# A change to a kernel

A Trainium2 kernel in raw Bass. Each change is traced through the code before it is run; then its result is given, and at the end why.

## The inputs

From the reference program:

~~~python
kernel_name = 'mk_gps_d1_gnn_r8_d0a8af'
~~~

The reference program's inputs, by name, type and shape:

~~~text
x: float32 [6250, 256]
src: int32 [100000]
dst: int32 [100000]
edge_attr_18: float32 [100000, 18]
L0_gnn_Wqkv: float32 [256, 512]
L0_gnn_bqkv: float32 [512]
L0_gnn_Wk_rpe: float32 [18, 128]
L0_gnn_bk_rpe: float32 [128]
L0_gnn_Wq_rpe: float32 [18, 128]
L0_gnn_bq_rpe: float32 [128]
L0_mix_Wqkv: float32 [768, 256]
L0_mix_bqkv: float32 [768]
L0_mix_Wproj: float32 [256, 256]
L0_mix_bproj: float32 [256]
L0_mix_temperature: float32 [1, 8, 1, 1]
L0_ffn_Wr: float32 [256, 8]
L0_ffn_br: float32 [8]
L0_ffn_W1: float32 [8, 256, 256]
L0_ffn_b1: float32 [8, 256]
L0_ffn_g1: float32 [8, 256]
L0_ffn_be1: float32 [8, 256]
L0_ffn_m1: float32 [8, 256]
L0_ffn_v1: float32 [8, 256]
L0_ffn_W2: float32 [8, 256, 256]
L0_ffn_b2: float32 [8, 256]
L0_ffn_g2: float32 [8, 256]
L0_ffn_be2: float32 [8, 256]
L0_ffn_m2: float32 [8, 256]
L0_ffn_v2: float32 [8, 256]
L0_ffn_Wo: float32 [8, 256, 256]
L0_ffn_bo: float32 [8, 256]
~~~

## The kernel

This version passes the check below. Parts that the changes do not touch are left out, as marked.

~~~python
from contextlib import ExitStack
import numpy as np
import concourse.bass as bass
from concourse import mybir
F32 = mybir.dt.float32
BF16 = mybir.dt.bfloat16
I32 = mybir.dt.int32
F32R = mybir.dt.float32r
ALU = mybir.AluOpType
ACT = mybir.ActivationFunctionType
AX = mybir.AxisListType.X
ENG = mybir.EngineType
P = 128
N, D = 6250, 256
NB = 49
# ... lines 16 to 20 left out
CH = 8
STEPS = 104
SLOTS = CH * STEPS * P
REC = 32
# ... lines 25 to 31 left out
NE = 8
CB = 7
NEG = -1.0e38
MSCALE = float(MD) ** 0.25
C_ID, C_IOTA, C_BEFORE, C_AFTER = 0, 128, 256, 384
C_SEL = 512
C_P = C_SEL + 7 * 128
C_MASK = C_P + 1
C_TILE = C_MASK + NB
C_END = C_TILE + CH * STEPS
def constants():
# ... lines 43 to 50 left out
    for part in range(3):
        for dd in range(4):
            sel[part * MD + i, 0, dd * MD + i] = 1
            for j in range(4):
                sel[part * MD + (i + 4 * j + dd) % MD, 1 + j, dd * MD + i] = 1
        sel[part * MD + i, 5, i] = 1
        sel[part * MD + (i + 16) % MD, 6, i] = 1
        sel[part * MD + i, 6, MD + i] = 1
    sel[96, 5, MD:2 * MD + 1] = 1
    sel[96, 6, 2 * MD] = 1
    c[:, C_P] = r
# ... lines 62 to 69 left out
    def f32(self, *shape, dt=None):
        n = int(np.prod(shape))
        assert self.at + n <= self.end, (self.at, n, self.end)
        ap = self.arena[:, self.at:self.at + n]
        self.at += n
        if dt is not None:
            ap = ap.bitcast(dt)
        return split(ap, shape)
# ... lines 78 to 115 left out
def at_start(b, n):
    return isinstance(b, int) and b < n
def need(eng, sem, value):
    if isinstance(value, int) and value <= 0:
        return
    eng.wait_ge(sem, value)
# ... lines 122 to 125 left out
def one_hot_rows(k, dve, low, high, n):
    col = lambda row: k.cols[:, row, bass.ds(n * 8, 8)].rearrange("p (j o) -> p j o", o=1)
    dve.tensor_tensor(high, over(k.iota_b[:, 0:NB], (0, 8), (1, NB)), col(3).to_broadcast([P, 8, NB]), ALU.is_equal)
    return dve.tensor_tensor(low, over(k.iota_b, (0, 8), (1, P)), col(2).to_broadcast([P, 8, P]), ALU.is_equal)
def phase_setup(nc, k):
    w = Space(k.arena, k.WORK0, k.BIG2)
    lin, scol_i, tcol_i, half = (w.f32(ET, dt=I32) for _ in range(4))
    bias = w.f32(k.bias3.shape[1])
    rest, part2, part3 = w.f32(k.bias3.shape[1]), w.bf16(k.bias3.shape[1]), w.bf16(k.bias3.shape[1])
    kept = Space(k.arena, k.BIG2, k.MT0)
    slin, llin, k.blank = kept.f32(ET), kept.bf16(ET), kept.f32(BLANK, REC)
    with ExitStack() as ctx:
        s = sems(nc, k, "setup", "loaded low_row ints blanked stored consts bias parts moved")
# ... lines 139 to 142 left out
        def _(sp):
# ... lines 144 to 146 left out
            sp.dma_start(bias[0:1, 0:1280], k.node_bias).then_inc(s["bias"], 16)
            sp.dma_start(bias[0:1, 1280:], k.proj_bias).then_inc(s["bias"], 16)
            sp.dma_start(k.cst, k.consts).then_inc(s["consts"], 16)
# ... lines 150 to 154 left out
            sp.dma_start(k.row_lo.rearrange("(p c) -> p c", p=P), llin).then_inc(k.rows_stored, 16)
            sp.wait_ge(s["moved"], 32)
        @block.scalar
        def _(act):
            act.wait_ge(s["consts"], 16)
            act.copy(k.ident_b, k.cst[:, C_ID:C_ID + P])
            act.copy(k.iota_b, k.cst[:, C_IOTA:C_IOTA + P])
            act.copy(k.sel_b, split(k.cst[:, C_SEL:C_SEL + 7 * P], (7, P)))
        @block.vector
        def _(dve):
# ... lines 165 to 168 left out
            dve.wait_ge(s["bias"], 32)
            dve.tensor_copy(k.bias3[0:1, :], bias[0:1, :]).then_inc(s["parts"], 1)
            dve.wait_ge(s["parts"], 1)
            dve.tensor_tensor(rest[0:1, :], bias[0:1, :], k.bias3[0:1, :], ALU.subtract).then_inc(s["parts"], 1)
# ... lines 173 to 191 left out
def phase_nodes(nc, k):
# ... lines 193 to 204 left out
    with ExitStack() as ctx:
        s = sems(nc, k, "nodes", "passed weights set x_in0 x_in1 stats mean var root_v inv xn xT_ps xT proj gnn mixed "
                 "squared qpart v1 norm2 root_n clip recip factor normed split qT_ps qT "
# ... lines 208 to 213 left out
        def _(sp):
# ... lines 215 to 217 left out
            def default_records(first):
                sp.dma_start(k.records[bass.ds(first, BLANK * P), :].rearrange("(p r) f -> p r f", p=P),
# ... lines 220 to 245 left out
        def _(pe):
# ... lines 247 to 253 left out
            def project(b, u):
                pe.wait_ge(s["xT"], b + 1)
                need(pe, s["mixed"], 3 * b)
                for bank, wt, c0, n, at in ((1, wg, 0, 512, 0), (2, wm, 0, 512, 512), (3, wm, 512, 256, 1024)):
                    for c in range(2):
                        pe.matmul(ps[:, bank, 0:n], xT[:, u, c, :], wt[:, c, c0:c0 + n],
                                  start=(c == 0), stop=False)
                    mm = pe.matmul(ps[:, bank, 0:n], k.ones_b[0:3, :], k.bias3[0:3, at:at + n],
                                   start=False, stop=True)
                mm.then_inc(s["proj"], 1)
# ... lines 264 to 272 left out
            for b, u in blocks(pe):
# ... lines 274 to 278 left out
                if not at_start(b, 1):
                    histogram(b - 1, 1 - u)
                    project(b - 1, 1 - u)
                if not at_start(b, 2):
                    queries_T(b - 2, u)
            histogram(NB - 1, 0)
            project(NB - 1, 0)
# ... lines 286 to 288 left out
        def _(act):
# ... lines 290 to 296 left out
            def keep(b, u):
                act.wait_ge(s["proj"], b + 1)
# ... lines 299 to 302 left out
                act.activation(mix[:, u, 0:8], split(ps[:, 2, 0:D], (8, MD)), ACT.Copy,
                               scale=MSCALE).then_inc(s["mixed"], 1)
# ... lines 305 to 312 left out
            for b, u in blocks(act):
                act.wait_ge(s["xT_ps"], b + 1)
                need(act, s["proj"], b - 1)
# ... lines 316 to 318 left out
                if not at_start(b, 2):
                    root_of_norms(b - 2, u)
                if not at_start(b, 1):
                    keep(b - 1, 1 - u)
                if not at_start(b, 2):
# ... lines 324 to 329 left out
        def _(dve):
# ... lines 331 to 342 left out
            def layer_norm(b, u):
# ... lines 344 to 347 left out
                dve.tensor_scalar(xn[:, u, :], xb[:, u, :], stat[:, u, 6:7], stat[:, u, 10:11],
                                  ALU.subtract, ALU.mult).then_inc(s["xn"], 1)
            def attention_inputs(b, u):
                first = at_start(b, 2)
                q = k.qtab[:, bass.ds(b, 1)].rearrange("p o t d -> p (o t) d")
                dve.wait_ge(s["gnn"], b + 1)
                dve.tensor_scalar(qs[:, u, :], gnn[:, u, 0:P], GD ** -0.5, None, ALU.mult).then_inc(s["qpart"], 1)
                dve.wait_ge(s["mixed"], 3 * b + 3)
                if not first:
                    dve.wait_ge(w_out[u], 8 * (b - u))
                mask = k.cst[:, bass.ds(C_MASK + b, 1)]
                dve.tensor_scalar(v1[:, u, :, 1:33], mix[:, u, 16:24], mask, None, ALU.mult).then_inc(s["v1"], 1)
                dve.tensor_scalar(v1[:, u, :, 0:1], split(ones[:, 0:MH], (MH, 1)), mask, None,
                                  ALU.mult).then_inc(s["v1"], 1)
# ... lines 362 to 372 left out
                dve.reciprocal(nrm[:, u, 3], nrm[:, u, 2]).then_inc(s["recip"], 1)
                dve.wait_ge(s["qpart"], 5 * b + 4)
                dve.tensor_tensor(q[:, 2], rest[:, u, :], q[:, 1], ALU.subtract).then_inc(s["qpart"], 1)
                dve.wait_ge(s["recip"], b + 1)
                dve.scalar_tensor_tensor(nrm[:, u, 4], nrm[:, u, 3], MSCALE, factor, ALU.mult,
                                         ALU.mult).then_inc(s["factor"], 1)
                dve.wait_ge(s["factor"], b + 1)
                if not first:
                    dve.wait_ge(e_out[u], 8 * (b - u))
                fac = nrm[:, u, 4]
                dve.tensor_tensor(qn[:, u], mix[:, u, 0:8], over(fac, (1, 8), (0, MD)),
                                  ALU.mult).then_inc(s["normed"], 1)
                fk = nrm[:, u, 4, 8:16]
                dve.tensor_tensor(kext[:, u, :, 0:32], mix[:, u, 8:16], over(fk, (1, 8), (0, 32)),
                                  ALU.mult).then_inc(s["normed"], 1)
                dve.tensor_tensor(kext[:, u, :, 32:48], mix[:, u, 8:16, 0:16], over(fk, (1, 8), (0, 16)),
                                  ALU.mult).then_inc(s["normed"], 1)
# ... lines 390 to 406 left out
            for b, u in blocks(dve):
# ... lines 408 to 412 left out
                if not at_start(b, 2):
# ... lines 414 to 418 left out
def phase_kv_sums(nc, k):
# ... lines 420 to 425 left out
    with ExitStack() as ctx:
        s = sems(nc, k, "kv", "set in0 in1 pairs lin used summed copied turned")
# ... lines 428 to 438 left out
        def _(dve):
# ... lines 440 to 443 left out
            for b, u in blocks(dve):
                dve.wait_ge(arrived[u], 16 * (b - u) + 32)
                for half in (0, 1):
                    need(dve, s["used"], 2 * b + half - 1)
                    a = kext[:, u, 4 * half:4 * half + 4]
                    dve.tensor_tensor(over(kk[:, half], (PAIRS, 4), (MD, ND), (1, MD)),
                                      over(a, (48, 4), (0, ND), (1, MD)),
                                      over(a, (48, 4), (1, ND), (1, MD)), ALU.mult).then_inc(s["pairs"], 1)
        @block.tensor
        def _(pe):
# ... lines 454 to 459 left out
            for b, u in blocks(pe):
                for half in (0, 1):
                    pe.wait_ge(s["pairs"], 2 * b + half + 1)
                    pe.wait_ge(s["lin"], 2 * b + half + 1)
                    for j in range(4):
                        h = 4 * half + j
                        hp, side = h // 2, 64 * (h % 2)
                        pe.matmul(ps[side:side + 33, hp, :], v1[:, u, h, :], kk[:, half, j, 0:512],
                                  start=False, stop=False, skip_group_check=True)
                        mm = pe.matmul(ps[side:side + 33, 4, 65 * hp:65 * hp + 65], v1[:, u, h, :],
# ... lines 470 to 478 left out
        def _(act):
# ... lines 480 to 482 left out
                    need(act, s["used"], 2 * b + half - 1)
                    act.copy(over(kk[:, half, 0, 544:], (PAIRS, 4), (1, MD)),
                             kext[:, u, 4 * half:4 * half + 4, 0:32]).then_inc(s["lin"], 1)
            act.wait_ge(s["used"], 2 * NB)
            for side in (0, 64):
                r = slice(side, side + 33)
                for hp in range(4):
                    act.mul(sums[r, hp, 0:32], ps[r, hp, 0:32], 0.5)
                    act.copy(sums[r, hp, 32:512], ps[r, hp, 32:512])
                    act.mul(sums[r, hp, 512:544], ps[r, 4, 65 * hp:65 * hp + 32], 0.5)
                    act.mul(sums[r, hp, 544:576], ps[r, 4, 65 * hp + 32:65 * hp + 64], MSCALE ** 2)
                    last = act.mul(sums[r, hp, 576:577], ps[r, 4, 65 * hp + 64:65 * hp + 65], MSCALE ** 4)
            last.then_inc(s["copied"], 1)
            act.wait_ge(s["turned"], 1)
            for bank in range(5):
                for side in (0, 1):
                    src = split(ps[:, bank, :], (4, P))[:, :, 64 * side:64 * side + 33]
                    dst = k.mt[:, 4 * bank:4 * bank + 4, side, :]
                    act.copy(dst[:, :, 32 * side:32 * side + 32], src[:, :, 1:33])
                    act.copy(dst[:, :, 64 + 32 * side:96 + 32 * side], src[:, :, 0:1].to_broadcast([P, 4, 32]))
def phase_starts(nc, k):
    w = Space(k.arena, k.WORK0, k.COLS0)
    ones, one_b = w.f32(P), w.bf16(P)
    tot, count, tiles, ends, first = w.f32(NB), w.f32(NB, dt=I32), w.f32(NB), w.f32(NB), w.f32(NB)
    whole = w.f32(NB, dt=I32)
    end_col, after = w.f32(2), w.bf16(CH * STEPS)
    half = CH * STEPS // 2
    ps = k.ps
    with ExitStack() as ctx:
        s = sems(nc, k, "starts", "set sums turned col after blocks d")
        block = ctx.enter_context(nc.Block())
        @block.tensor
        def _(pe):
            pe.wait_ge(s["set"], 1)
            pe.matmul(ps[:, 1, 0:NB], ones, k.start, start=True, stop=True)
            pe.matmul(ps[:, 2, 0:NB], k.cst[:, C_AFTER:C_AFTER + P], k.start, start=True,
                      stop=True).then_inc(s["sums"], 1)
            pe.wait_ge(s["d"], 5)
            pe.transpose(ps[0:NB, 3, 0:P], ends, k.ident).then_inc(s["turned"], 1)
            pe.wait_ge(s["after"], 1)
            for c in range(2):
                mm = pe.matmul(ps[0:1, 4 + c, 0:half], one_b[0:NB, 0:1], after[0:NB, c * half:(c + 1) * half],
                               start=True, stop=True)
            mm.then_inc(s["blocks"], 1)
        @block.vector
        def _(dve):
            done = 0
            def then(ins):
                nonlocal done
                done += 1
                ins.then_inc(s["d"], 1)
                dve.wait_ge(s["d"], done)
            dve.memset(one_b, 1.0)
            dve.memset(ones, 1.0).then_inc(s["set"], 1)
            dve.wait_ge(s["sums"], 1)
            then(dve.tensor_scalar(tot, ps[:, 1, 0:NB], float(P - 1), None, ALU.add))
            then(dve.tensor_copy(count, tot))
            then(dve.tensor_scalar(whole, count, 7, None, ALU.arith_shift_right))
            then(dve.tensor_copy(tiles, whole))
            then(dve.tensor_tensor_scan(ends, ones[:, 0:NB], tiles, 0.0, ALU.mult, ALU.add))
            then(dve.tensor_tensor(first, ends, tiles, ALU.subtract))
            then(dve.scalar_tensor_tensor(k.start, first, float(P), ps[:, 2, 0:NB], ALU.mult, ALU.add))
            dve.wait_ge(s["turned"], 1)
            dve.tensor_copy(end_col[0:NB, 0:1], ps[0:NB, 3, 0:1]).then_inc(s["col"], 1)
            dve.wait_ge(s["col"], 1)
            dve.tensor_scalar(after[0:NB, :], k.cst[0:NB, C_TILE:C_END], end_col[0:NB, 0:1], None,
                              ALU.is_ge).then_inc(s["after"], 1)
            dve.wait_ge(s["blocks"], 1)
            for c in range(2):
                dve.tensor_scalar(k.blocks[0:1, c * half:(c + 1) * half], ps[0:1, 4 + c, 0:half], float(NB - 1),
                                  None, ALU.min)
def phase_mix_scatter(nc, k):
    w = Space(k.arena, k.WORK0, k.MT0)
    wp = w.f32(4, D)
    qT = w.bf16(2, 4, P)
    a_sb = w.f32(2, 2, 4 * P)
    qq = w.f32(2, 5, 4 * P)
    xb, y, yT, xo, rn = w.f32(2, D), w.f32(4, P), w.f32(4, P), w.f32(2, D), w.f32(4, P)
    row_s, row_lo = w.f32(2, 8 * P), w.bf16(2, 8 * P)
    low_T, low, high = w.f32(2, 8, P), w.bf16(2, 8, P), w.bf16(2, 8, NB)
# ... lines 563 to 569 stand in the diff
        s = sems(nc, k, "mix", "weights q_in0 q_in1 x_in0 x_in1 a_ps a4_ps b_ps a_sb a4_sb qq y y_sb recip yT "
# ... lines 571 to 577 stand in the diff
        block = ctx.enter_context(nc.Block())
        @block.sync
        def _(sp):
            sp.dma_start(wp[0:64], k.proj_w).then_inc(s["weights"], 16)
            sp.wait_ge(e["set"], 1)
            sp.wait_ge(k.rows_stored, 32)
            for b, u in blocks(sp):
# ... lines 585 to 590 stand in the diff
                                 ).then_inc(rows[half], 16)
                    need(sp, stored[2 * u + half], 64 * (b - u))
                    sp.dma_start(rec[:, 2 * u + half, :, 0:R_ONE], k.attr[:, bass.ds(n * 8, 8), :]
                                 ).then_inc(attr[2 * u + half], 16)
                    need(sp, s["qq"], 5 * n - 5)
                    sp.dma_start(qT[0:97, half],
                                 k.qT_rows[bass.ds(b * 97, 97), 512 * half:512 * half + 512].rearrange(
                                     "p (h n) -> p h n", h=4)).then_inc(q_in[half], 16)
                need(sp, s["xo"], b - 1)
# ... lines 600 to 605 stand in the diff
            pool.wait_ge(k.blanks_stored, 16 * (SLOTS // (BLANK * P)))
# ... lines 607 to 612 stand in the diff
                    pool.sem_inc(e["passed"])
                    for j in range(8):
                        pool.indirect_dma_start(out=k.records, out_offset=bass.IndirectOffsetOnAxis(
                            ap=slot[:, v, j:j + 1], axis=0), in_=rec[:, v, j, :], in_offset=None
# ... lines 617 to 622 stand in the diff
                n = (NB + 1 - u) // 2
                pool.wait_ge(out[u], 16 * n)
                pool.wait_ge(stored[2 * u], 128 * n)
                pool.wait_ge(stored[2 * u + 1], 128 * n)
        @block.tensor
        def _(pe):
            def sum_head(b, half, j):
                n = 2 * b + half
                if j == 0:
                    pe.wait_ge(s["qq"], 5 * n + 5)
                    if half == 0:
                        need(pe, s["y_sb"], b)
                hp, side = (4 * half + j) // 2, j % 2
                for g in range(5):
                    r = slice(0, P) if g < 4 else slice(0, 65)
                    mm = pe.matmul(ps[:, 4, hp * P:(hp + 1) * P], k.mt[r, 5 * hp + g, side, :],
                                   qq[r, half, g, j * P:(j + 1) * P], start=(g == 0 and side == 0),
                                   stop=(g == 4 and side == 1))
# ... lines 641 to 647 stand in the diff
                pe.matmul(ps[:, 5, 0:D], k.ones_b[0:3, :], k.bias3[0:3, 1280:], start=False,
                          stop=True).then_inc(s["proj"], 1)
            def count(n, u, part):
                for j in range(8):
                    c0, m = (j + 1, 7 - j) if part == 0 else (0, j + 1)
                    if m:
                        mm = pe.matmul(ps[:, 6, c0 * NB:(c0 + m) * NB], low[:, u, j, :],
                                       over(high[:, u, j, :], (0, m), (1, NB)), start=False, stop=False,
                                       skip_group_check=True)
                return mm
            def count_own(n, u):
                pe.wait_ge(e["hot"], n + 1)
                count(n, u, 0).then_inc(e["count"], 1)
# ... lines 661 to 666 stand in the diff
                                   start=True, stop=True)
                mm.then_inc(e["looked"], 1)
            pe.matmul(ps[:, 6, 0:8 * NB], k.ident, over(k.start, (0, 8), (1, NB)), start=True, stop=False,
                      skip_group_check=True)
            def first_factors(b, half):
                n = 2 * b + half
                q = qT[0:97, half].rearrange("p h n -> p (h n)")
                pe.wait_ge(q_in[half], 16 * (b + 1))
                need(pe, s["a_sb"], n)
                pe.matmul(ps[:, 0, :], k.sel_b[0:97, 0, :], q, start=True, stop=True).then_inc(s["a_ps"], 1)
                need(pe, s["a4_sb"], n)
                pe.matmul(ps[0:65, 1, :], k.sel_b[0:97, 5, 0:65], q, start=True,
                          stop=True).then_inc(s["a4_ps"], 1)
            pe.wait_ge(s["weights"], 16)
            first_factors(0, 0)
            for b, _ in blocks(pe):
                first = at_start(b, 1)
                for half in (0, 1):
                    n = 2 * b + half
                    q = qT[0:97, half].rearrange("p h n -> p (h n)")
                    for g in range(5):
                        m = 5 * half + g
                        need(pe, s["qq"], 10 * b + m - 1)
                        if g < 4:
                            pe.matmul(ps[:, 2 + m % 2, :], k.sel_b[0:97, 1 + g, :], q, start=True,
                                      stop=True).then_inc(s["b_ps"], 1)
                        else:
                            pe.matmul(ps[0:65, 2 + m % 2, :], k.sel_b[0:97, 6, 0:65], q, start=True,
                                      stop=True).then_inc(s["b_ps"], 1)
                        if g >= 1:
                            if half == 1:
                                sum_head(b, 0, g - 1)
                            elif not first:
                                sum_head(b - 1, 1, g - 1)
                        if g in (0, 2) and not (first and n == 0):
# ... lines 702 to 714 stand in the diff
                act.wait_ge(e["count"], n + 1)
                need(act, e["looked"], n - 1)
                act.copy(table[:, u], split(ps[:, 6, 0:8 * NB], (8, NB))).then_inc(e["table"], 1)
            def first_factors(n, half):
                act.wait_ge(s["a_ps"], n + 1)
                need(act, s["qq"], 5 * n - 5)
                act.copy(a_sb[:, half, 0], ps[:, 0, :]).then_inc(s["a_sb"], 1)
                act.wait_ge(s["a4_ps"], n + 1)
# ... lines 723 to 730 stand in the diff
                for half in (0, 1):
                    n = 2 * b + half
                    if not at_start(n, 1):
                        tables(n - 1, 1 - half)
                    if not (isinstance(b, int) and n == LAST):
# ... lines 736 to 741 stand in the diff
                             k.cols[:, 0:3, bass.ds(n * 8, 8)]).then_inc(e["fields"], 1)
            keep_sums(NB - 1)
            tables(LAST, 1)
        @block.vector
        def _(dve):
            def divide(b, part):
# ... lines 748 to 758 stand in the diff
                if not at_start(b, 2):
                    dve.wait_ge(out[u], 8 * (b - u))
                dve.tensor_tensor(xo[:, u, :], ps[:, 5, 0:D], xb[:, u, :], ALU.add).then_inc(s["xo"], 1)
            def one_hot(b, u, part):
# ... lines 763 to 772 stand in the diff
                    for j in range(4 * part - 8, 4 * part - 4):
                        last = dve.scalar_tensor_tensor(junk_e[:, j, :], row_s[:, u, j * P:(j + 1) * P],
                                                        k.cols[:, 1, bass.ds(n * 8 + j, 1)],
                                                        k.cst[:, C_BEFORE:C_BEFORE + P], ALU.is_equal, ALU.mult,
                                                        accum_out=before[:, u, j:j + 1])
                if part == 3:
                    last.then_inc(e["ranks"], 1)
            def slots(n, u, v, b):
                dve.wait_ge(e["looked"], n + 1)
                dve.tensor_tensor(junk_g, split(ps[:, 7, 0:8 * NB], (8, NB)), high[:, u], ALU.mult
                                  ).then_inc(e["summed"], 1)
                dve.wait_ge(e["summed"], n + 1)
                dve.tensor_reduce(rank[:, u, :], junk_g, AX, ALU.add).then_inc(e["ranked"], 1)
# ... lines 786 to 791 stand in the diff
            for b, u in blocks(dve):
                start = at_start(b, 1)
                for half in (0, 1):
                    n = 2 * b + half
                    dve.wait_ge(s["a_sb"], n + 1)
                    dve.wait_ge(s["a4_sb"], n + 1)
                    need(dve, s["y"], n - 1)
                    for g in range(5):
                        m = 5 * half + g
                        r = slice(0, P) if g < 4 else slice(0, 65)
                        dve.wait_ge(s["b_ps"], 10 * b + m + 1)
                        dve.tensor_tensor(qq[r, half, g], ps[r, 2 + m % 2, :], a_sb[r, half, int(g == 4)],
# ... lines 804 to 810 stand in the diff
                        elif half == 1:
                            slots(n - 1, 0, 2 * u, b)
                        elif not start:
                            slots(n - 1, 1, 3 - 2 * u, b - 1)
            add(NB - 2, 1)
            divide(NB - 1, 0)
            divide(NB - 1, 1)
            slots(LAST, 1, 1, NB - 1)
            add(NB - 1, 0)
def records_of(k, g):
    return k.records.rearrange("(c g e) f -> g e c f", c=CH, g=STEPS)[bass.ds(g, 1)].rearrange(
        "o e c f -> (o e) c f")
def blocks_of(nc, k, g, engine):
    return nc.values_load_multi_w_load_instructions(
        k.blocks[0:1, bass.ds(g * CH, CH)], engines=[engine], min_val=0, max_val=NB - 1,
        skip_runtime_bounds_check_because="phase_starts keeps them at most NB - 1")[1]
def phase_compat(nc, k):
    w = Space(k.arena, k.WORK0, k.BIG1)
    rec, kg = w.f32(4, CH, REC), w.f32(4, CH, P)
    t_int = w.f32(4, CH, dt=I32)
    hot, hot_T = w.bf16(2, CH, P), w.bf16(2, CH, P)
    rec_T = w.f32(2, 2, P)
    ks, prod = w.f32(2, 4, P), w.f32(2, 4, P)
    score, node = w.f32(4, CH, GH), w.f32(4, CH, GH)
    wr = w.f32(4, 2 * P)
    ps = k.ps
    with ExitStack() as ctx:
        s = sems(nc, k, "compat", "passed weights r_in0 r_in1 r_in2 r_in3 t k_in0 k_in1 k_in2 k_in3 hot hot_ps hot_T "
                 "rec_ps rec_T qk ks prod score node turned stored")
        r_in = (s["r_in0"], s["r_in1"], s["r_in2"], s["r_in3"])
        k_in = (s["k_in0"], s["k_in1"], s["k_in2"], s["k_in3"])
        block = ctx.enter_context(nc.Block())
        @block.sync
        def _(sp):
            sp.dma_start(wr, k.rpe_w).then_inc(s["weights"], 16)
            for g, v in fours(sp, STEPS):
                need(sp, s["rec_ps"], g - 3)
                need(sp, s["hot"], g - 3)
                need(sp, s["node"], g - 3)
                sp.dma_start(rec[:, v], records_of(k, g)).then_inc(r_in[v], 16)
        @block.gpsimd
        def _(pool):
            for g, v in fours(pool, STEPS):
                pool.wait_ge(s["t"], g + 1)
                need(pool, s["ks"], 2 * g - 6)
                pool.sem_inc(s["passed"])
                for c in range(CH):
                    pool.indirect_dma_start(out=kg[:, v, c, :], out_offset=None, in_=k.k_rows,
                                            in_offset=bass.IndirectOffsetOnAxis(ap=t_int[:, v, c:c + 1], axis=0)
                                            ).then_inc(k_in[v], 16)
        @block.tensor
        def _(pe):
            def products(g, v):
                u = v % 2
                blk = blocks_of(nc, k, g, ENG.PE)
                pe.wait_ge(s["rec_T"], g + 1)
                pe.wait_ge(s["hot_T"], g + 1)
                for half in (0, 1):
                    need(pe, s["prod"], 2 * g + half - 1)
                    for j in range(4):
                        c = 4 * half + j
                        bank, at = 2 + 2 * half + j // 2, (j % 2) * 2 * P
                        pe.matmul(ps[:, bank, at:at + 2 * P], rec_T[:, u, half, :], wr[:, j, :], start=True,
                                  stop=False, skip_group_check=True)
                        for part in range(3):
                            q = k.qtab[:, bass.ds(blk[c], 1), part, :].rearrange("p o d -> p (o d)")
                            mm = pe.matmul(ps[:, bank, at:at + P], hot_T[:, u, c, :], q, start=False,
                                           stop=(part == 2), skip_group_check=True)
                    mm.then_inc(s["qk"], 1)
            def turn(g, v):
                pe.wait_ge(s["score"], 2 * g + 2)
                pe.wait_ge(s["node"], g + 1)
                need(pe, s["stored"], g)
                pe.transpose(ps[:, 6, 0:P], score[:, v].rearrange("p c h -> p (c h)"), k.ident)
                pe.transpose(ps[:, 6, P:2 * P], node[:, v].rearrange("p c h -> p (c h)"),
                             k.ident).then_inc(s["turned"], 1)
            pe.wait_ge(s["weights"], 16)
            for g, v in fours(pe, STEPS):
                pe.wait_ge(r_in[v], 4 * (g - v) + 16)
                need(pe, s["rec_T"], g)
                for half in (0, 1):
                    mm = pe.transpose(ps[:, 1, half * P:(half + 1) * P],
                                      rec[:, v, 4 * half:4 * half + 4].rearrange("p c f -> p (c f)"), k.ident)
# ... lines 894 to 899 left out
                if not at_start(g, 1):
                    products(g - 1, (v - 1) % 4)
                if not at_start(g, 3):
# ... lines 903 to 907 left out
        def _(act):
# ... lines 909 to 912 left out
            for g, v in fours(act, STEPS):
# ... lines 914 to 920 left out
                act.copy(node[:, v], over(rec[:, v, 0, R_S:], (REC, CH), (0, GH))).then_inc(s["node"], 1)
                if not at_start(g, 3):
# ... lines 923 to 926 left out
        def _(dve):
            def scores(g, v):
                dve.wait_ge(k_in[v], 32 * (g - v) + 128)
                for half in (0, 1):
# ... lines 931 to 940 left out
                    dve.tensor_tensor(product, qk[:, :, :, 0:P], sum_, ALU.mult).then_inc(s["prod"], 1)
# ... lines 942 to 947 left out
            for g, v in fours(dve, STEPS):
                dve.wait_ge(r_in[v], 4 * (g - v) + 16)
                need(dve, k_in[v], 32 * (g - v))
                dve.tensor_copy(t_int[:, v, :], over(rec[:, v, 0, R_T:], (REC, CH))).then_inc(s["t"], 1)
                need(dve, s["hot_ps"], g - 1)
                for c in range(CH):
                    last = dve.tensor_scalar(hot[:, v % 2, c, :], k.iota_b, rec[:, v, c, R_LO:R_LO + 1], None,
                                             ALU.is_equal)
                last.then_inc(s["hot"], 1)
                if not at_start(g, 2):
# ... lines 958 to 960 left out
def phase_seg_max(nc, k):
# ... lines 962 to 966 left out
    with ExitStack() as ctx:
# ... lines 968 to 981 left out
        def _(dve):
# ... lines 983 to 991 left out
            then(dve.tensor_scalar(breaks[:, 1:L], breaks[:, 1:L], NEG, None, ALU.mult))
# ... lines 993 to 1001 left out
            first, last, fwd, bwd = (row[0:1, n] for n in range(4))
            from_left, from_right, apart, many, both = (carry[0:1, n] for n in range(5))
            then(dve.memset(carry[0:1], NEG))
            dve.tensor_tensor(apart[:, 1:CH], first[:, 1:CH], last[:, 0:CH - 1], ALU.not_equal)
            then(dve.tensor_tensor(many, first, last, ALU.not_equal))
            dve.tensor_scalar(apart[:, 1:CH], apart[:, 1:CH], NEG, None, ALU.mult)
            then(dve.tensor_scalar(many, many, NEG, None, ALU.mult))
            for c in range(1, CH):
                then(dve.tensor_tensor(both[:, c], from_left[:, c - 1], many[:, c - 1], ALU.add))
                then(dve.tensor_tensor(both[:, c], both[:, c], fwd[:, c - 1], ALU.max))
                then(dve.tensor_tensor(from_left[:, c], both[:, c], apart[:, c], ALU.add))
            for c in range(CH - 2, -1, -1):
                then(dve.tensor_tensor(both[:, c], from_right[:, c + 1], many[:, c + 1], ALU.add))
                then(dve.tensor_tensor(both[:, c], both[:, c], bwd[:, c + 1], ALU.max))
                then(dve.tensor_tensor(from_right[:, c], both[:, c], apart[:, c + 1], ALU.add))
# ... lines 1017 to 1023 left out
def phase_messages(nc, k):
    w = Space(k.arena, 0, k.BIG1)
    rec, vg = w.f32(4, CH, REC), w.f32(4, CH, D)
# ... lines 1027 to 1029 left out
    with ExitStack() as ctx:
# ... lines 1031 to 1036 left out
        def _(sp):
            for g, v in fours(sp, STEPS):
                need(sp, s["hot"], g - 3)
                sp.dma_start(rec[:, v], records_of(k, g)).then_inc(r_in[v], 16)
# ... lines 1041 to 1051 left out
        def _(act):
# ... lines 1053 to 1056 left out
            for g, v in fours(act, STEPS):
                need(act, s["ex_ps"], g - 1)
                act.activation(ex[:, v % 2, :], k.scores[:, bass.ds(g * P, P)], ACT.Exp).then_inc(s["ex"], 1)
                if not at_start(g, 1):
# ... lines 1061 to 1063 left out
        def _(pe):
# ... lines 1065 to 1072 left out
            for g, v in fours(pe, STEPS):
# ... lines 1074 to 1076 left out
                if not at_start(g, 2):
# ... lines 1078 to 1081 left out
        def _(dve):
# ... lines 1083 to 1088 left out
            def messages(g, v, c):
# ... lines 1090 to 1092 left out
                dve.tensor_tensor(split(msg[:, v % 2, c, 0:D], (GH, 16)), split(vg[:, v, c], (GH, 16)),
                                  over(msg[:, v % 2, c, D:], (1, GH), (0, 16)), ALU.mult).then_inc(s["msg"], 1)
            def both(g, v):
                blk = None if at_start(g, 1) else blocks_of(nc, k, g - 1, ENG.DVE)
# ... lines 1097 to 1103 left out
            for g, v in fours(dve, STEPS):
                dve.wait_ge(r_in[v], 4 * (g - v) + 16)
                need(dve, v_in[v], 32 * (g - v))
                dve.tensor_copy(t_int[:, v, :], over(rec[:, v, 0, R_T:], (REC, CH))).then_inc(s["t"], 1)
                dve.tensor_tensor(hot[:, v], over(k.iota_b, (0, CH), (1, P)), over(rec[:, v, 0, R_LO:], (REC, CH), (0, P)),
                                  ALU.is_equal).then_inc(s["hot"], 1)
                if not at_start(g, 2):
# ... lines 1111 to 1113 left out
def phase_norm2(nc, k):
    w = Space(k.arena, k.WORK0, k.BIG2)
    wr, bias, ones = w.f32(2, NE), w.f32(NE), w.f32(P)
# ... lines 1117 to 1119 left out
    with ExitStack() as ctx:
# ... lines 1121 to 1125 left out
        def _(sp):
            sp.dma_start(wr, k.route_w).then_inc(s["weights"], 16)
            sp.dma_start(bias[0:1, :], k.route_bias).then_inc(s["weights"], 16)
# ... lines 1129 to 1143 left out
        def _(pe):
            def logits(b, u):
# ... lines 1146 to 1149 left out
                pe.matmul(ps[0:NE, 1 + u, 0:P], bias[0:1, :], ones[0:1, :], start=False,
# ... lines 1151 to 1153 left out
            for b, u in blocks(pe):
# ... lines 1155 to 1159 left out
                if not at_start(b, 1):
# ... lines 1161 to 1163 left out
        def _(act):
# ... lines 1165 to 1171 left out
            for b, u in blocks(act):
# ... lines 1173 to 1178 left out
                if not at_start(b, 1):
# ... lines 1180 to 1182 left out
        def _(dve):
            def residual(b, u):
# ... lines 1185 to 1189 left out
                dve.tensor_tensor(split(g1[:, u, :], (GH, 16)), split(acc[:, 0:D], (GH, 16)),
                                  over(inv_den[:, u, :], (1, GH), (0, 16)), ALU.mult).then_inc(s["g1"], 1)
# ... lines 1192 to 1204 left out
            for b, u in blocks(dve):
# ... lines 1206 to 1211 left out
                dve.tensor_scalar(xn[:, u, :], x1[:, u, :], stat[:, u, 6:7], stat[:, u, 10:11],
                                  ALU.subtract, ALU.mult).then_inc(s["xn"], 1)
def phase_route(nc, k):
# ... lines 1215 to 1219 left out
    with ExitStack() as ctx:
# ... lines 1221 to 1255 left out
        def _(dve):
# ... lines 1257 to 1269 left out
            then(dve.tensor_tensor(k.gate, low, over(sinv, (1, NB), (0, NE)), ALU.mult))
# ... lines 1271 to 1275 left out
            for layer in (0, 1):
                bias, gain, shift, mean, _var = (k.bn_sb[:, 5 * layer + n, :] for n in range(5))
                then(dve.reciprocal(v[4], v[2 * layer]))
                then(dve.tensor_tensor(k.scale[:, layer, :], gain, v[4], ALU.mult))
                then(dve.tensor_tensor(v[5], bias, mean, ALU.subtract))
                then(dve.tensor_tensor(v[6], v[5], k.scale[:, layer, :], ALU.mult))
                then(dve.tensor_tensor(k.shift[:, layer, :], v[6], shift, ALU.add))
def phase_experts(nc, k):
# ... lines 1284 to 1290 left out
    with ExitStack() as ctx:
# ... lines 1292 to 1300 left out
        def _(sp):
# ... lines 1302 to 1305 left out
            for r in rounds(sp, ROUNDS):
# ... lines 1307 to 1314 left out
                if at_start(r, 1):
# ... lines 1316 to 1324 left out
        def _(pe):
            def three_passes(out, hi, lo, moving_hi, moving_lo):
                passes = [(hi, moving_hi), (hi, moving_lo), (lo, moving_hi)]
# ... lines 1328 to 1332 left out
            def hidden(r, e, layer):
                for ot in (0, 1):
                    m = 4 * e + 2 * layer + ot
                    need(pe, s["h"], 4 * NE * r + m - 1)
                    for half in (0, 1):
                        n = slice(half * HALF, (half + 1) * HALF)
                        unit = slice(ot * P, (ot + 1) * P)
                        hi, lo = (x_hi, x_lo) if layer == 0 else (h_hi[:, 0], h_lo[:, 0])
                        mm = three_passes(ps[:, 2 * (m % 2) + half, 0:HALF],
                                          lambda c: w_hi[:, layer, e, c, unit], lambda c: w_lo[:, layer, e, c, unit],
                                          lambda c: hi[:, c, n], lambda c: lo[:, c, n])
# ... lines 1344 to 1362 left out
            for r in rounds(pe, ROUNDS):
                first = isinstance(r, int)
                pe.wait_ge(s["x_lo"], r + 1)
                for e in range(NE):
                    if first:
# ... lines 1368 to 1371 left out
                    elif not first:
# ... lines 1373 to 1379 left out
        def _(act):
            for r in rounds(act, ROUNDS):
                for e in range(NE):
                    for layer in (0, 1):
                        for ot in (0, 1):
# ... lines 1385 to 1387 left out
                            act.activation(split(h[:, m % 2], (2, HALF)),
                                           ps[:, 2 * (m % 2):2 * (m % 2) + 2, 0:HALF], ACT.Relu,
                                           bias=k.shift[:, layer, 2 * e + ot:2 * e + ot + 1],
                                           scale=k.scale[:, layer, 2 * e + ot:2 * e + ot + 1]).then_inc(s["h"], 1)
        @block.vector
        def _(dve):
# ... lines 1394 to 1415 left out
            def add(r, e):
                for nb in range(CB):
# ... lines 1418 to 1421 left out
                    dve.scalar_tensor_tensor(y[:, nb, :], ps[:, 4 + (CB * e + nb) % 4, 0:D], gate, y[:, nb, :],
                                             ALU.mult, ALU.add).then_inc(s["y"], 1)
# ... lines 1424 to 1433 left out
            for r in inner_rounds(dve, ROUNDS):
                first = isinstance(r, int)
                for e in range(NE):
                    if at_start(r, 1) and e + 1 < NE:
                        weights(e + 1)
                    parts(r, e, 0)
                    if e == NE - 1 and not (first and r == ROUNDS - 1):
# ... lines 1441 to 1443 left out
                    elif not at_start(r, 1):
# ... lines 1445 to 1453 left out
def build(nc, x, src_lin, src_col, dst_col, attr, consts, gnn_w, mix_w, node_bias, temperature, proj_w, proj_bias,
# ... lines 1455 to 1462 left out
    k.row_s, k.row_lo = scratch("row_s", [EP]), scratch("row_lo", [EP], BF16)
    k.records = scratch("records", [SLOTS, REC])
# ... lines 1465 to 1469 left out
    with ExitStack() as ctx:
# ... lines 1471 to 1476 left out
        k.cst = c.f32(C_END + C_END % 2)[:, 0:C_END]
# ... lines 1478 to 1481 left out
        k.gate, k.scale, k.shift, k.bn_sb = c.f32(NB, NE), c.f32(2, 16), c.f32(2, 16), c.f32(10, 16)
        k.ident = k.cst[:, C_ID:C_ID + P]
# ... lines 1484 to 1514 left out
def layout(inputs):
# ... lines 1516 to 1526 left out
    one = np.concatenate([np.concatenate([a["L0_gnn_Wq_rpe"], a["L0_gnn_Wk_rpe"]], 1),
                          np.concatenate([row(a["L0_gnn_bq_rpe"]), row(a["L0_gnn_bk_rpe"])], 1),
                          np.zeros((REC - 19, 2 * P), f)])
    rpe = np.zeros((4, REC, 4, 2 * P), f)
# ... lines 1531 to 1560 left out
~~~

## The check

Each version is built for the chip and then run in the instruction-level simulator with its race detector on. The run must end, and the outputs must be finite and agree with the reference within bounds. A version can fail by a data race, a semaphore race, a deadlock, NaN or inf, wrong values, a read of memory that it has not written, or a refusal by the build. The simulator fills memory that was never written with NaN and refuses most reads of bytes that still belong to an earlier tile.

## Change 1, to the kernel above

~~~diff
--- before.py
+++ after.py
@@ -563,7 +563,7 @@
     table = w.f32(2, 8, NB)
     junk_e, junk_g = w.f32(8, P), w.f32(8, NB)
     before, rank, slot = w.f32(2, 8), w.f32(2, 8), w.f32(4, 8, dt=I32)
-    rec = w.f32(4, 8, REC)
+    rec, minus_p = w.f32(4, 8, REC), w.f32(2)[:, 0:1]
     ps = k.ps
     LAST = 2 * NB - 1
     with ExitStack() as ctx:
@@ -571,7 +571,7 @@
                  "proj xo out0 out1")
         q_in, x_in, out = (s["q_in0"], s["q_in1"]), (s["x_in0"], s["x_in1"]), (s["out0"], s["out1"])
         e = sems(nc, k, "edges", "passed set rows0 rows1 attr0 attr1 attr2 attr3 hot high fields count table looked "
-                 "summed ranked ranks slots stored0 stored1 stored2 stored3")
+                 "summed ranked ranks slots apart low_T stored0 stored1 stored2 stored3")
         rows = (e["rows0"], e["rows1"])
         attr = (e["attr0"], e["attr1"], e["attr2"], e["attr3"])
         stored = (e["stored0"], e["stored1"], e["stored2"], e["stored3"])
@@ -585,6 +585,7 @@
                 for half in (0, 1):
                     n = 2 * b + half
                     need(sp, e["ranks"], n - 1)
+                    need(sp, e["low_T"], n - 1)
                     sp.dma_start(row_s[:, half, :], k.row_s[bass.ds(n * 8 * P, 8 * P)].partition_broadcast(P)
                                  ).then_inc(rows[half], 16)
                     sp.dma_start(row_lo[:, half, :], k.row_lo[bass.ds(n * 8 * P, 8 * P)].partition_broadcast(P)
@@ -600,6 +601,10 @@
                 sp.dma_start(xb[:, u, :], k.x[bass.ds(b * P, P), :]).then_inc(x_in[u], 16)
         @block.gpsimd
         def _(pool):
+            def normalise(b):
+                pool.wait_ge(s["recip"], 2 * b + 2)
+                need(pool, s["proj"], b)
+                pool.tensor_tensor(yT[0:64], y[0:64], rn[0:64], ALU.mult).then_inc(s["yT"], 1)
             def store(b, u):
                 pool.wait_ge(s["xo"], b + 1)
                 pool.dma_start(k.xm_rows[bass.ds(b * P, P), :], xo[:, u, :]).then_inc(out[u], 16)
@@ -607,6 +612,8 @@
             for b, u in blocks(pool):
                 for half in (0, 1):
                     v = 2 * u + half
+                    if half == 1 and not at_start(b, 1):
+                        normalise(b - 1)
                     pool.wait_ge(attr[v], 8 * (b - u) + 16)
                     pool.wait_ge(e["fields"], 2 * b + half + 1)
                     pool.wait_ge(e["slots"], 2 * b + half + 1)
@@ -617,6 +624,7 @@
                         ).then_inc(stored[v], 16)
                 if not at_start(b, 2):
                     store(b - 2, u)
+            normalise(NB - 1)
             store(NB - 2, 1)
             store(NB - 1, 0)
             for u in (0, 1):
@@ -641,7 +649,7 @@
                 if j == 3:
                     mm.then_inc(s["y"], 1)
             def project(b):
-                pe.wait_ge(s["yT"], 2 * b + 2)
+                pe.wait_ge(s["yT"], b + 1)
                 need(pe, s["xo"], b)
                 for hp in range(4):
                     pe.matmul(ps[:, 5, 0:D], yT[0:64, hp, :], wp[0:64, hp, :], start=(hp == 0), stop=False)
@@ -661,6 +669,7 @@
             def look_up(n, u):
                 pe.wait_ge(e["table"], n + 1)
                 count(n, u, 1)
+                pe.wait_ge(e["low_T"], n + 1)
                 need(pe, e["summed"], n)
                 for j in range(8):
                     mm = pe.matmul(ps[:, 7, j * NB:(j + 1) * NB], low_T[:, u, j, :], table[:, u, j, :],
@@ -702,13 +711,14 @@
                             (count_own, look_up)[g // 2](n - 1, 1 - half)
                         if g == 3 and not (isinstance(b, int) and n == LAST):
                             first_factors(b + half, 1 - half)
-                        if half == 1 and not first and g == 4:
-                            project(b - 1)
+                        if half == 0 and g == 1 and not at_start(b, 2):
+                            project(b - 2)
             for j in range(4):
                 sum_head(NB - 1, 1, j)
             count_own(LAST, 1)
+            project(NB - 2)
+            look_up(LAST, 1)
             project(NB - 1)
-            look_up(LAST, 1)
         @block.scalar
         def _(act):
             def tables(n, u):
@@ -723,8 +733,16 @@
                 act.copy(a_sb[0:65, half, 1], ps[0:65, 1, :]).then_inc(s["a4_sb"], 1)
             def keep_sums(b):
                 act.wait_ge(s["y"], 2 * b + 2)
-                need(act, s["yT"], 2 * b)
+                need(act, s["yT"], b)
                 act.copy(y, split(ps[:, 4, :], (4, P))).then_inc(s["y_sb"], 1)
+            def columns(b, u):
+                n = 2 * b + u
+                act.wait_ge(rows[u], 32 * (b + 1))
+                need(act, e["looked"], n - 1)
+                lo = low_T[:, u].rearrange("p j e -> p (j e)")
+                act.activation(lo, row_lo[:, u, :], ACT.Abs, bias=minus_p).then_inc(e["apart"], 1)
+                act.wait_ge(e["apart"], n + 1)
+                act.activation(lo, lo, ACT.Relu, bias=1.0, scale=-1.0).then_inc(e["low_T"], 1)
             act.wait_ge(e["set"], 1)
             first_factors(0, 0)
             for b, u in blocks(act):
@@ -736,6 +754,7 @@
                         first_factors(n + 1, 1 - half)
                     if half == 0 and not at_start(b, 1):
                         keep_sums(b - 1)
+                    columns(b, half)
                     v = 2 * u + half
                     need(act, stored[v], 64 * (b - u))
                     act.copy(rec[:, v, :, R_T:R_LO + 1].rearrange("p e f -> p f e"),
@@ -748,11 +767,8 @@
                 hp = slice(2 * part, 2 * part + 2)
                 if part == 0:
                     dve.wait_ge(s["y_sb"], b + 1)
+                    need(dve, s["yT"], b)
                 dve.reciprocal(rn[0:64, hp], y[64:128, hp]).then_inc(s["recip"], 1)
-                dve.wait_ge(s["recip"], 2 * b + part + 1)
-                if part == 0:
-                    need(dve, s["proj"], b)
-                dve.tensor_tensor(yT[0:64, hp], y[0:64, hp], rn[0:64, hp], ALU.mult).then_inc(s["yT"], 1)
             def add(b, u):
                 dve.wait_ge(s["proj"], b + 1)
                 dve.wait_ge(x_in[u], 8 * (b - u) + 16)
@@ -763,10 +779,8 @@
                 n = 2 * b + u
                 if part == 0:
                     dve.wait_ge(rows[u], 32 * (b + 1))
+                if part == 1:
                     need(dve, e["looked"], n - 1)
-                    dve.tensor_scalar(low_T[:, u].rearrange("p j e -> p (j e)"), row_lo[:, u, :],
-                                      k.cst[:, C_P:C_P + 1], None, ALU.is_equal)
-                if part == 1:
                     need(dve, e["slots"], n - 1)
                     one_hot_rows(k, dve, low[:, u], high[:, u], n).then_inc(e["hot"], 1)
                 if part >= 2:
@@ -786,6 +800,7 @@
                 dve.wait_ge(e["ranked"], n + 1)
                 need(dve, stored[v], 64 * (b - v // 2))
                 dve.tensor_tensor(slot[:, v, :], before[:, u, :], rank[:, u, :], ALU.add).then_inc(e["slots"], 1)
+            dve.tensor_scalar(minus_p, k.cst[:, C_P:C_P + 1], -1.0, None, ALU.mult)
             dve.memset(rec, 0.0).then_inc(e["high"], 1)
             dve.wait_ge(e["high"], 1)
             dve.memset(rec[:, :, :, R_ONE:R_ONE + 1], 1.0).then_inc(e["set"], 1)
@@ -804,7 +819,7 @@
                                           ALU.mult).then_inc(s["qq"], 1)
                         if g in (1, 2) and half == 1 and not start:
                             divide(b - 1, g - 1)
-                        if g == 1 and half == 0 and not at_start(b, 2):
+                        if g == 3 and half == 0 and not at_start(b, 2):
                             add(b - 2, u)
                         if g < 4:
                             one_hot(b, half, g)
~~~

### Trace

1. The hunks in order:
   - `minus_p = w.f32(2)[:, 0:1]`: 8 new bytes per partition.
   - New semaphores `apart` and `low_T`.
   - SP: extra wait `need(sp, e["low_T"], n - 1)` before `row_s`/`row_lo` loads.
   - Pool: `normalise(b)` writes `yT` from `y` and `rn`; called in half 1 for `b-1`, and after the loop for 48.
   - PE `project` waits `yT` for b+1, not 2b+2.
   - PE `look_up` waits `low_T` n+1.
   - PE: project(b-2) at half 0, g 1; new tail order.
   - ACT `keep_sums` waits `yT` b; new `columns` writes `low_T[:, u]`, called each half.
   - DVE `divide` loses its multiply; `one_hot` loses the `low_T` write, and its `looked` wait moves to part 1; `minus_p` is written first; `add(b-2)` moves to g 3.

2. Is `minus_p` ready when ACT reads it? DVE writes it, then `memset(rec)` increments `high`, DVE waits for it, and a further memset increments `set`. ACT's `act.wait_ge(e["set"], 1)` precedes every `columns`. DVE is strict FIFO, and two later instructions stand between that write and the increment, one of them behind a semaphore wait. It is fp32 [P,1], legal as a per-partition bias.

3. Is the arithmetic of `columns` an equality? |row_lo - p| for row numbers 0..127 is an integer up to 127, exact in bf16. Relu(1 - that) is 1 at zero distance and 0 from distance 1 up. A negative pad value would give 0 too. The in-place second pass waits `apart >= n+1`, and one increment is made per n. Abs and Relu are filler functions in every table set, according to the Trainium skill on activation tables. `bias=1.0` is a plain constant; how the builder carries it is not printed.

4. `low_T[:, u]` reuse: columns(n) needs `looked >= n-1`, so look_up(n-2), the last reader of that slot, has finished. For n=2 that is looked 1, which look_up(0) gives. The read side is `pe.wait_ge(e["low_T"], n + 1)`, ahead of the matmuls that read it. `hot` no longer covers these bytes, and this line takes its place.

5. `row_lo` reuse: `rows[u]` gets 32 per trip. ACT waits 32(b+1). SP refills for n after `low_T >= n-1`, so columns(n-2) is done; `ranks` covers `row_s`. Both waiters on `rows[u]` have passed before its next increments, as ranks and low_T each imply that wait. No mixed count arises.

6. Moved `looked` wait: `low` and `high` are written only in `one_hot_rows`, at part 1, right after `need(dve, e["looked"], n - 1)`. Part 0 now holds just the rows wait in the printed lines. `before` is written at parts 2 and 3, after the retained `slots` wait. The move leaves nothing exposed.

7. `y`, `rn`, `yT`. normalise(b) waits `recip >= 2b+2`; two reciprocals per block give exactly that. `divide` waited `y_sb >= b+1` before, so ACT's copy is ordered through DVE. Rewriting `rn`: divide(b,0) needs `yT >= b`, that is normalise(b-1), and part 1 follows it in order. Rewriting `y`: keep_sums(b) needs `yT >= b`, which implies the reciprocals of b-1 as well. Rewriting `yT`: Pool needs `proj >= b`, so project(b-1) has read it. Operands are SBUF fp32 [64,4,128], all starting at partition 0. No PSUM is involved, so Pool may execute it.

8. Bank 5: project(b) needs `xo >= b`, so add(b-1) has read the bank. Projects run for 0..46 in the loop (b=2..48), then 47 and 48: 49 in all. `proj` counts match add's b+1.

9. Can the loop deadlock? Trip b=2 by hand. PE at half 0, g 1 waits `yT >= 1`. Pool makes normalise(0) in block 1 half 1, after block 1 half 0 scatters, which wait `slots >= 3`. slots(2) runs on DVE in block 1 half 1 after `looked >= 3`, from PE's look_up(2) at n=3, g 2. PE meets no yT wait in block 1. recip 2 comes from divide(0,·) in block 1 half 1, using keep_sums(0) in ACT block 1 half 0, using `y >= 2` from PE at n=2, g 4. The chain only points backward.

10. DVE in block 2 half 0, g 3 waits `proj >= 1`, issued by PE at g 1 of the same half, needing `yT` 1, traced in step 9, and qq counts DVE has already given. ACT's keep_sums(1) waits y 4, PE at n=4, g 4, needing `qq` 23, which DVE gives at g 2; no cycle with `add` at g 3. In the same ACT half, columns(4) comes after keep_sums, but PE's look_up(3) at n=4 needs only low_T 4, made by columns(3). Does PE's look_up(4) wait at n=5 need anything later? It needs low_T 5, which columns(4) gives in n=4.

11. Middle trip b=20: normalise(19) on Pool needs `proj >= 19`, project(18) at PE block 20 half 0, which needs yT 19 from block 19. add(18) at DVE needs `out[0]` 8·18 = 144 = 9 stores of u=0, the last being store(16), issued at the end of Pool block 18. That needs slots(37), done on DVE at n=38. SP's x load for 20 waits xo 19, add(18); the next row loads follow it and serve block 21 only.

12. Tail. PE: sum_head(48,1), count_own(97), project(47) waiting yT 48 (Pool block 48 half 1, before its slots 98 wait), then look_up(97), project(48). Pool reaches normalise(48) only after `slots >= 98`. DVE's slots(97) waits `looked >= 98`. If project(48) stood ahead of look_up this would close a ring; the new order puts look_up first. DVE's add(47) has proj 48; divide(48) has y_sb 49 from keep_sums(48), needing yT 48. tables(97) follows keep_sums, whose y 98 is already issued. Pool's store(46) needs xo 47, given in block 48. Then yT 49, proj 49 and add(48) complete.

13. Space and semaphores: growth is 8 bytes, and the arena limits are left out, so no sum is formed. Two more semaphores bring this phase to 43 named ones.

14. Weighing: no open fault. The riskiest new access is Pool's read of `y`/`rn` and write of `yT`, closed by `pool.wait_ge(s["recip"], 2 * b + 2)` with `need(pool, s["proj"], b)`; the riskiest order is the tail, closed by look_up(LAST, 1) ahead of project(NB - 1). The remaining doubt is the arena end and the constant bias in the builder. The forecast is that the version passes.

Verdict before the run: it passes the check (chance of passing: 86 in 100).

### Result

The version passed the check.

## Why change 1 passed

A near version deadlocked:

~~~text
DeadlockException: Deadlock detected!
simulate(): machine quiescent with 6 timeline(s) still parked — deadlock:
  Core 0: PL waits for DVE, DVE waits for PE, PE waits for PL.
  The program has branches, so an instruction said to be still to come may never run.
  Core 0: PL is stuck at I-1929 (EventSemaphore, just before kernel.py:620): edges_slots (Sem203) is 3 and must be >= 4. DVE I-3482 (TensorTensor, kernel.py:802) would add 1, but comes 28 instructions after I-3397, where DVE is stuck; 6 more instructions would add to it.
[cut]
~~~

From that version to this one:

~~~diff
--- before.py
+++ after.py
@@ -613,4 +613,6 @@
                 for half in (0, 1):
                     v = 2 * u + half
+                    if half == 1 and not at_start(b, 1):
+                        normalise(b - 1)
                     pool.wait_ge(attr[v], 8 * (b - u) + 16)
                     pool.wait_ge(e["fields"], 2 * b + half + 1)
@@ -621,6 +623,4 @@
                             ap=slot[:, v, j:j + 1], axis=0), in_=rec[:, v, j, :], in_offset=None
                         ).then_inc(stored[v], 16)
-                if not at_start(b, 1):
-                    normalise(b - 1)
                 if not at_start(b, 2):
                     store(b - 2, u)
@@ -718,6 +718,6 @@
             count_own(LAST, 1)
             project(NB - 2)
+            look_up(LAST, 1)
             project(NB - 1)
-            look_up(LAST, 1)
         @block.scalar
         def _(act):
~~~

The delicate point is where Pool computes `yT`. In block 2, half 0, g 1, PE runs `project(0)` and waits for `yT` 1. The kernel places `normalise(b - 1)` at the start of half 1, ahead of `pool.wait_ge(e["slots"], 2 * b + half + 1)`. So the highest `slots` count ahead of `normalise(0)` is that of the block 1, half 0 scatters, `slots` 3; its own wait is for `recip` 2.

The near version called it after both halves. Pool then had to pass `slots` 4 first, and its message shows exactly that: `edges_slots` "is 3 and must be >= 4". The fourth increment comes from `slots(3)`, which DVE issues in block 2, half 0. DVE was parked 28 instructions earlier, likely on `b_ps` 23, the g 2 product that PE issues after `project(0)`. That gives the printed ring: Pool on DVE, DVE on PE, PE on Pool.

The tail holds by the same rule. `look_up(LAST, 1)` precedes `project(NB - 1)`, because `normalise(NB - 1)` follows the wait for `slots` 98, and `slots(97)` needs `looked` 98. The near version's reversed tail would close a second ring; it stopped in the loop first, so that is not run.

The deciding rule comes from the code and the message: an in-order queue must not wait for a value whose producer depends on that queue's later instructions.

On a chip. No chip run of this version is shown, and a pass in the simulator leaves that open.

The trace in hindsight. The forecast was right. Step 9 decided it: `normalise(0)` stands "after block 1 half 0 scatters, which wait slots >= 3", and `slots(2)` follows `look_up(2)` at n=3. Step 12 closed the tail ring through `looked` 98. Step 14 ranked the tail order as the riskiest order, while the near version's message shows the ring in the loop; step 9 had already closed that one. The counts hold when recounted: `qq` 23 for PE at n=4, g 4; nine u=0 stores making 144; 49 projections; 19 plus 24 semaphores making 43. The arena end and the lowering of `bias=1.0` rested on unprinted matters, and the pass settles both for the build and the simulator.

To carry over. When a computation moves to another engine's in-order queue, list the waits standing ahead of it there and check, for the first trips and the tail, that none needs work which its consumer issues after waiting for the result.
